# A change to a kernel

A Trainium2 kernel in raw Bass. Each change is traced through the code before it is run; then its result is given, and at the end why.

## The inputs

The reference program's inputs, by name, type and shape:

~~~text
r_item_emb_d128: float32 [2048, 128]
r_item_id: int32 [2048]
r_likes_level: int32 [2048]
r_views_level: int32 [2048]
r_item_seq: int32 [2048, 50]
L0_rec_item_table: float32 [91718, 128]
L0_rec_cate_table: float32 [11, 128]
L0_rec_mm_w: float32 [128, 128]
L0_rec_mm_b: float32 [128]
L0_rec_mm_ln_g: float32 [128]
L0_rec_mm_ln_b: float32 [128]
L0_rec_aw1: float32 [512, 64]
L0_rec_ab1: float32 [64]
L0_rec_aw2: float32 [64, 1]
L0_rec_ab2: float32 [1]
L0_rec_se_w1: float32 [5, 2]
L0_rec_se_b1: float32 [2]
L0_rec_se_w2: float32 [2, 5]
L0_rec_se_b2: float32 [5]
L0_rec_bil_W: float32 [4, 128, 128]
L0_rec_cross_K: float32 [2, 1920, 1920]
L0_rec_cross_bias: float32 [2, 1920]
L0_rec_w1: float32 [1920, 512]
L0_rec_b1: float32 [512]
L0_rec_ln1g: float32 [512]
L0_rec_ln1b: float32 [512]
L0_rec_w2: float32 [512, 256]
L0_rec_b2: float32 [256]
L0_rec_ln2g: float32 [256]
L0_rec_ln2b: float32 [256]
L0_rec_w3: float32 [256, 1]
L0_rec_b3: float32 [1]
~~~

## The kernel

This version passes the check below. Parts that the changes do not touch are left out, as marked.

~~~python
from contextlib import ExitStack
import concourse.bass as bass
from concourse import mybir
ALU = mybir.AluOpType
ACT = mybir.ActivationFunctionType
AX = mybir.AxisListType
F32 = mybir.dt.float32
F32R = mybir.dt.float32r
I32 = mybir.dt.int32
P = 128
EMB = 128
SEQ = 50
# ... lines 13 to 19 stand in the diff
NB = TPC * P
GRP = 10
SUB = 5
NG = SEQ // GRP
KG = 5
# ... lines 25 to 32 stand in the diff
H2 = 256
RING = 4
WRING = 6
LOOK = RING - 1
FINAL = 9
SBUFS = 3
BANKS = 3
# ... lines 40 to 42 left out
DMA = 16
ROWS = {}
_at = 0
for _name, _n in (("mm_b", EMB), ("mm_g", EMB), ("mm_lb", EMB), ("ab1", HID), ("aw2", HID), ("b1", H1),
                  ("b2", H2), ("se_w1", 2 * FIELDS), ("se_b1", 2), ("se_w2", 2 * FIELDS), ("se_b2", FIELDS),
# ... lines 48 to 54 left out
for _name, _n in (("g1", 4), ("lb1", 4), ("g2", 2), ("lb2", 2), ("w3", 2 * TPC * TPC), ("cb", 2 * FEATS), ("ab1t", 1), ("aw2h", 2)):
    COLS[_name] = (_at, _at + _n)
    _at += _n
NCOLS = _at
# ... lines 59 to 73 stand in the diff
        self.fc = TILES[chunk - 1] if chunk else 0
# ... lines 75 to 96 stand in the diff
        plan[fetch].fetch = plan[aim].aim = plan[swing].swing = plan[s - 1].share = plan[s].neg = t
        gate = last + 2 if t < TILES[0] else last + 3
# ... lines 99 to 105 stand in the diff
    ins.then_inc(sem, 1)
    eng.wait_ge(sem, 1).then_inc(sem, -1)
def build(nc, idx_d, table_d, cate_d, embT_d, rows_d, cols_d, mmw_d, aw1_d, bil_d, kx_d, w1_d, w2_d, out_d, ntiles):
    assert sum(TILES) == ntiles
    with ExitStack() as ctx:
# ... lines 111 to 118 left out
        xps = ps("xps", [P, BANKS + 1, 512])
        FCB = BANKS
        mps = xps[:, FCB, :]
        aps = ps("aps", [P, 2 * 512])
        tps = aps[:, 0:SUB * P]
# ... lines 124 to 127 left out
        spare = xps[:, 0:2, :].rearrange("p k n -> p (k n)")
        tps2 = spare[:, 0:SUB * P]
        gps2 = spare[:, SUB * P:(SUB + 1) * P]
        hscore2 = xps[:, 2, 0:GRP]
        x_at = -(-nc.sbuf_base // 32) * 32
        x1f = sb("x1f", [P, TPC, FEATS, P])
        x0f = sb("x0f", [P, TPC, FEATS, P])
# ... lines 135 to 140 left out
        raw = sb("raw", [P, WRING, KG * P])
# ... lines 142 to 161 left out
        cb = tiny[:, 0:2]
# ... lines 163 to 181 left out
        dn = sb("dn", [P, TPC * H1 // P, P])
# ... lines 183 to 209 left out
        def col(name, k, n=1):
            a, _ = COLS[name]
            return cols[:, a + k:a + k + n]
# ... lines 213 to 229 left out
        raw_landed = [sem(f"raw_landed{i}") for i in range(WRING)]
        w_free = sem("w_free")
        x1_free = sem("x1_free")
# ... lines 233 to 239 left out
        x_ready = sem("x_ready")
        x0_free = sem("x0_free")
        bank_free = sem("bank_free")
        mm_done = sem("mm_done")
        xnew_ready = sem("xnew_ready")
# ... lines 245 to 247 left out
        e_landed = [sem(f"e_landed{i}") for i in range(NG)]
# ... lines 249 to 262 left out
        sum_done = sem("sum_done")
        scaled = sem("scaled")
# ... lines 265 to 284 left out
        logits_ready = sem("logits_ready")
        lexp_ready = sem("lexp_ready")
# ... lines 287 to 298 stand in the diff
        raw_final = e[:].rearrange("p s d -> p (s d)")
        hi_final = X1h[:].rearrange("p t f b -> p (t f b)")
        lo_final = X1l[:].rearrange("p t f b -> p (t f b)")
        def raw_slot(w):
            return w % WRING
# ... lines 304 to 307 left out
        def by_tile(x, c):
            return x.rearrange("p (t b) -> p t b", b=P)[:, 0:TILES[c], :]
        def fresh(c, layer, n):
            return (x1f, x0f)[layer][:, 0:TILES[c], n, :]
        def e_sub(t, g, u, s):
            return e[:, groups(t)[g][0] + 2 * s + u, :]
        def landed(t, g):
            if (t, g) == (LAST, NG):
                return e_last, 2 * TAPER[NG][1] * DMA
            less = 2 * TAPER[NG][1] if g == NG - 1 and t >= LAST else 0
# ... lines 318 to 320 left out
        def _(sp):
            sp.dma_start(idx_all[:, 0, :], idx_d[:, 0, :]).then_inc(idx_first, DMA)
            sp.dma_start(idx_all[:, 1:ntiles, :], idx_d[:, 1:ntiles, :]).then_inc(idx_in, DMA)
            sp.dma_start(dn[:].rearrange("p f b -> p (f b)"), embT_d).then_inc(img_in, DMA)
# ... lines 325 to 327 left out
            sp.dma_start(cols[:], cols_d).then_inc(consts_in, DMA)
            sp.dma_start(aw1, aw1_d.rearrange("(q p) n -> p q n", p=P)).then_inc(consts_in, DMA)
# ... lines 330 to 336 stand in the diff
                    sp.wait_ge(e_done, 1)
                    for f in range(ENDING, TOTAL):
                        sp.dma_start(final_slot(raw_final, f), source(f)).then_inc(final_landed, DMA)
                if w >= WRING:
                    sp.wait_ge(w_free, 1).then_inc(w_free, -1)
                src = source(w)
                sp.dma_start(raw[:, raw_slot(w), 0:width(w)], src).then_inc(raw_landed[raw_slot(w)], DMA)
            sp.wait_ge(out_stored, CHUNKS * DMA)
# ... lines 345 to 383 left out
        def _(pe):
            mm = nc.tensor.matmul
# ... lines 386 to 421 left out
            def score(to=hscore, n=SUB):
                pe.wait_ge(hid_ready, 1).then_inc(hid_ready, -1)
                for s in range(n):
                    last = mm(to[:, 2 * s:2 * s + 2], hidT[:, s * P:(s + 1) * P], col("aw2h", 0, 2), start=True, stop=True)
                last.then_inc(score_ready, 1)
            def head_share(t):
# ... lines 428 to 430 left out
                mm(mps[:, P:2 * P], A02[:], tT[:, par, :], start=True, stop=True)
                mm(mps[:, 2 * P:2 * P + 1], tT[:, par, :], avec[:], start=True, stop=True).then_inc(m_ready, 1)
            def tail_turn2(t):
                pe.wait_ge(se_ready, 1).then_inc(se_ready, -1)
                pe.wait_ge(tp2_free, 1).then_inc(tp2_free, -1)
                for f in range(FIELDS):
                    last = nc.tensor.transpose(tps2[:, f * P:(f + 1) * P], S[:, t % SBUFS, f, :], ident[:])
                last.then_inc(tp2_ready, 1)
            def tail_turn(t):
                pe.wait_ge(se_ready, 1).then_inc(se_ready, -1)
                pe.wait_ge(tp_free, 1).then_inc(tp_free, -1)
                for f in range(FIELDS):
                    last = nc.tensor.transpose(tps[:, f * P:(f + 1) * P], S[:, t % SBUFS, f, :], ident[:])
                last.then_inc(tp_ready, 1)
            def tail_bilinear(t):
                pe.wait_ge(seT_ready, 1).then_inc(seT_ready, -1)
                pe.wait_ge(bank4_free, 1).then_inc(bank4_free, -1)
                x = x0f[:, t] if t < TILES[0] else dn
# ... lines 449 to 500 stand in the diff
                    k = kg * KG + i
                    if n == 0:
                        pe.wait_ge(x_ready, 1).then_inc(x_ready, -1)
                    wh, wl = Wh[:, split_slot(w), i * P:(i + 1) * P], Wl[:, low, i * P:(i + 1) * P]
                    m0 = mm(out, wh, Xh[:, 0:T, k, :], start=(k == 0), stop=False)
                    m1 = mm(out, wh, Xl[:, 0:T, k, :], start=False, stop=False)
                    m2 = mm(out, wl, Xh[:, 0:T, k, :], start=False, stop=(k == FEATS - 1))
                    if i == 0:
# ... lines 509 to 516 stand in the diff
                T = TILES[-1]
                for f in range(FINAL):
                    k = FEATS - FINAL + f
                    if b == 0:
                        pe.wait_ge(final_ready, 1).then_inc(final_ready, -1)
                        pe.wait_ge(x_ready, 1).then_inc(x_ready, -1)
                    w = ENDING + f
                    out, xh, xl = xps[:, b, :], X0h[:, b, k, :], X0l[:, b, k, :]
                    mm(out, xh, final_slot(hi_final, w), start=False, stop=False)
                    mm(out, xh, final_slot(lo_final, w), start=False, stop=False)
                    last = mm(out, xl, final_slot(hi_final, w), start=False, stop=(k == FEATS - 1))
                    if k == FEATS - 1:
                        last.then_inc(mm_done, 1)
                    if f == 0 and b > 1:
                        fc_w2(b - 2, b - 2)
# ... lines 532 to 540 stand in the diff
                whole = FEATS - FINAL if c == CHUNKS - 1 else FEATS
                for k, b in [(k, b) for k in range(whole) for b in tiles]:
                    if b == 0:
                        pe.wait_ge(w_ready, 1).then_inc(w_ready, -1)
                        pe.wait_ge(x_ready, 1).then_inc(x_ready, -1)
                    if k == 0 and b < BANKS:
# ... lines 547 to 553 stand in the diff
                    m0 = mm(out, xh, Wh[:, s, 0:H1], start=(k == 0), stop=False)
                    m1 = mm(out, xh, Wl[:, low, 0:H1], start=False, stop=False)
                    m2 = mm(out, xl, Wh[:, s, 0:H1], start=False, stop=(k == FEATS - 1))
                    if b == 0:
                        m0.then_inc(split_free, 1)
                        if c + 1 < CHUNKS and k:
                            m1.then_inc(x0_free, 1)
                    if b == 1:
                        m0.then_inc(w_free, 1)
                    if k == FEATS - 1 and b == 0:
                        m2.then_inc(mm_done, 1)
                if c + 1 < CHUNKS:
                    m2.then_inc(mm_done, 1)
                for b in range(T, BANKS):
                    pe.wait_ge(bank_free, 1).then_inc(bank_free, -1)
            def fc_turn1(j, bank=FCB):
# ... lines 570 to 572 left out
                for k in range(H1 // P):
                    last = nc.tensor.transpose(xps[:, bank, k * P:(k + 1) * P], h1[:, j, k * P:(k + 1) * P], ident[:])
                last.then_inc(fT_ready, 1)
            def fc_w2(j, bank=FCB):
# ... lines 577 to 579 left out
                for k in range(H1 // P):
                    last = mm(xps[:, bank, 0:H2], h1_T(j)[:, k, :], w2[:, k, :], start=(k == 0), stop=(k == H1 // P - 1))
                last.then_inc(fmm_ready, 1)
            def fc_turn2(js, bank=FCB):
# ... lines 584 to 586 left out
                for k in range(H2 // P):
                    for i, j in enumerate(js):
                        at = (len(js) * k + i) * P
                        last = nc.tensor.transpose(xps[:, bank, at:at + P], h2(j)[:, k * P:(k + 1) * P], ident[:])
                last.then_inc(fT_ready, 1)
            def fc_w3(T):
                pe.wait_ge(bank4_free, 1).then_inc(bank4_free, -1)
                for js in pairs(T):
                    pe.wait_ge(g_ready, 1).then_inc(g_ready, -1)
                    for j in js:
                        for k in range(H2 // P):
                            last = mm(mps[0:T, 0:P], col("w3", (k * TPC + j) * TPC, T), g2T([j], k)[:, 0, :],
                                      start=(j == 0 and k == 0), stop=(j == T - 1 and k == H2 // P - 1))
                last.then_inc(logits_ready, 1)
            def opening_step(p):
                if p.summed:
                    pe.wait_ge(hscore_free, 1).then_inc(hscore_free, -1)
                    score(hscore2, groups(p.summed[0])[p.summed[1]][1])
                if p.open:
                    hidden(False, groups(p.open[0])[p.open[1]][1])
                if p.pair is not None:
                    tail_bilinear(p.pair)
                if p.lift is not None:
                    tail_turn2(p.lift)
                if p.grp:
                    transposes(*p.grp, 0)
                    transposes2(*p.grp, p.swing is not None)
                elif p.swing is not None:
                    head_turn()
                if p.share is not None:
# ... lines 617 to 623 stand in the diff
                    hidden()
                if p.pair is not None:
# ... lines 626 to 632 stand in the diff
                    head_turn()
                if T and k == T + 3:
                    fc_turn2(pairs(T)[0])
                if T > 2 and k == T + 4:
# ... lines 637 to 643 stand in the diff
                    head_share(p.share)
                if p.open:
                    score()
                if p.lift is not None:
                    tail_turn(p.lift)
            images()
            pe.wait_ge(ident_ok, 1)
            pe.wait_ge(consts_ok, 1)
            for p in opening:
# ... lines 653 to 658 stand in the diff
                w1_products(c)
            T = TILES[-1]
# ... lines 661 to 672 left out
        def _(act):
            af = nc.scalar.activation
            def done(ins):
                link(act, act_done, ins)
            def images():
                act.wait_ge(img_var, 1).then_inc(img_var, -1)
                af(img_sd, img_mv[:, :, 1], ACT.Sqrt, bias=eps[:]).then_inc(img_sd_ready, 1)
                act.wait_ge(img_norm, 1).then_inc(img_norm, -1)
                flat = dn[:].rearrange("p t n -> p (t n)")
                af(flat, flat, ACT.Gelu).then_inc(img_gelu, 1)
                act.wait_ge(img_gelu, 1).then_inc(img_gelu, -1)
                act.dma_start(img_d.rearrange("t p n -> p t n"), dn[:]).then_inc(img_stored, DMA)
# ... lines 685 to 694 left out
            def copy_eT2(swing, n):
                act.wait_ge(tp2_ready, 1).then_inc(tp2_ready, -1)
                act.wait_ge(eT_free, 1).then_inc(eT_free, -1)
                if swing is not None:
                    af(tT[:, swing % 2, :], gps2, ACT.Copy).then_inc(tT_ready, 1)
                done(af(eT[:, 1, 0:n * P], tps2[:, 0:n * P], ACT.Copy))
                act.sem_inc(tp2_free, 1)
                act.sem_inc(eT_ready, 1)
            def copy_tT(t):
                act.wait_ge(tp_ready, 1).then_inc(tp_ready, -1)
                done(af(tT[:, t % 2, :], gps, ACT.Copy))
                act.sem_inc(tp_free, 1)
                act.sem_inc(tT_ready, 1)
            def exps(t, g):
                first, n = groups(t)[g]
                act.wait_ge(sc_ready, 1).then_inc(sc_ready, -1)
                if g:
                    af(corr[:, g:g + 1], nmax[:, g - 1:g], ACT.Exp, scale=-1.0, bias=nmax[:, g:g + 1])
                done(af(pw[:, g % 2, 0:2 * n], sc[:, first:first + 2 * n], ACT.Exp, bias=nmax[:, g:g + 1], accum_out=gsum[:, g:g + 1]))
                act.sem_inc(p_ready, 1)
            def weigh(t, g):
                first, n = groups(t)[g]
                for s in range(2 * n):
                    x = e[:, first + s, :]
                    last = af(x, x, ACT.Copy, scale=pw[:, g % 2, s:s + 1])
                last.then_inc(weighed, 1)
            def tail_gate():
                act.wait_ge(gate_ready, 1).then_inc(gate_ready, -1)
                af(g5[:], g5[:], ACT.Exp, scale=-1.0).then_inc(gexp_ready, 1)
# ... lines 724 to 736 stand in the diff
            def tail_store(t):
                act.wait_ge(dn_full, 1).then_inc(dn_full, -1)
                act.dma_start(dnn_d[t], dn[:, 0:FEATS, :]).then_inc(dnn_stored, DMA)
# ... lines 740 to 746 stand in the diff
                if w == ENDING:
                    act.wait_ge(final_landed, FINAL * DMA)
                af(final_slot(hi_final, w), final_slot(raw_final, w), ACT.Copy).then_inc(hi_done, 1)
            def rows_load(c):
                act.wait_ge(x1_free, 1).then_inc(x1_free, -1)
                act.wait_ge(dnn_stored, DMA * (BASE[c] + TILES[c] - TILES[0]))
                for i, (a, b) in enumerate(LOADS):
                    act.dma_start(x1f[:, 0:TILES[c], a:b, :],
                                  dnn_d[BASE[c]:BASE[c] + TILES[c], :, a:b, :].rearrange("t p f b -> p t f b")).then_inc(rows_landed[i], DMA)
            def r_hi(c, k):
# ... lines 757 to 759 left out
                act.wait_ge(x0_free, 1).then_inc(x0_free, -1)
                T = TILES[c]
                af(X0h[:, 0:T, k, :], x1f[:, 0:T, k, :], ACT.Copy).then_inc(hi_done, 1)
            def x_hi(c, layer, n):
                act.wait_ge(xnew_ready, 1).then_inc(xnew_ready, -1)
                Xh = X1h if layer == 0 else X0h
                af(Xh[:, 0:TILES[c], n, :], fresh(c, layer, n), ACT.Copy).then_inc(xhi_done, 1)
            def fc_sd(T):
                act.wait_ge(fvar_ready, 1).then_inc(fvar_ready, -1)
                af(fsd[:, 0:T], fmv[:, 0:T, 1], ACT.Sqrt, bias=eps[:]).then_inc(fsd_ready, 1)
            def fc_sd1(j):
                act.wait_ge(fvar_ready, 1).then_inc(fvar_ready, -1)
                af(fsd[:, j:j + 1], fmv[:, j, 1:2], ACT.Sqrt, bias=eps[:]).then_inc(fsd_ready, 1)
            def fc_gelu1(j, bank=FCB):
                act.wait_ge(fT_ready, 1).then_inc(fT_ready, -1)
                for k in range(H1 // P):
                    last = af(h1_T(j)[:, k, :], xps[:, bank, k * P:(k + 1) * P], ACT.Gelu, scale=col("g1", k), bias=col("lb1", k))
# ... lines 777 to 780 left out
            def fc_gelu2(js, bank=FCB):
                act.wait_ge(fT_ready, 1).then_inc(fT_ready, -1)
                n = len(js)
                for k in range(H2 // P):
                    last = af(g2T(js, k), xps[:, bank, n * k * P:n * (k + 1) * P].rearrange("p (t b) -> p t b", t=n),
                              ACT.Gelu, scale=col("g2", k), bias=col("lb2", k))
# ... lines 787 to 790 left out
            def fc_exp(c):
# ... lines 792 to 795 left out
                done(af(probs[0:T, :], mps[0:T, 0:P], ACT.Exp, scale=-1.0, bias=neg_b3[0:T, :]))
# ... lines 797 to 799 left out
                act.wait_ge(probs_ready, 1).then_inc(probs_ready, -1)
                act.dma_start(out_d[BASE[c]:BASE[c] + TILES[c], :], probs[0:TILES[c], :]).then_inc(out_stored, DMA)
# ... lines 802 to 809 stand in the diff
                if p.lift is not None:
                    tail_copy(p.lift, opened=True)
                if p.grp:
                    n = groups(p.grp[0])[p.grp[1]][1]
                    copy_eT(0, n)
                    copy_eT2(p.swing, n)
                elif p.swing is not None:
# ... lines 817 to 820 left out
                if p.gate is not None:
                    tail_gate()
            def step(p):
                c, k, T = p.chunk, p.k, p.fc
                if c and k == 0:
                    r_hi(c, FEATS - 1)
                if T and k == T + 6:
                    fc_exp(c - 1)
                if T and k == T + 7:
# ... lines 830 to 848 stand in the diff
                    copy_eT(1)
                elif p.swing is not None:
                    copy_tT(p.swing)
                if T and k == T + 3:
# ... lines 853 to 867 stand in the diff
                            final_hi(f)
# ... lines 869 to 877 left out
            act.wait_ge(consts_ok, 1).then_inc(consts_ok, -1)
# ... lines 879 to 884 stand in the diff
                w1_stage(c)
# ... lines 886 to 903 left out
            fc_exp(CHUNKS - 1)
            fc_out(CHUNKS - 1)
        @block.vector
        def _(dve):
            v = nc.vector
            def done(ins):
                link(dve, dve_done, ins)
            def images():
# ... lines 912 to 929 left out
                v.tensor_tensor(dn[:], dn[:], wide(2), ALU.add).then_inc(img_norm, 1)
# ... lines 931 to 951 left out
            def times_target(t, n=SUB):
                par = t % 2
                dve.wait_ge(eT_ready, 2).then_inc(eT_ready, -2)
                if n == SUB:
                    v.tensor_tensor(teT[:].rearrange("p u (s b) -> p (u s) b", b=P), eT[:].rearrange("p u (s b) -> p (u s) b", b=P),
                                    tT[:, par:par + 1, :].to_broadcast([P, GRP, P]), ALU.mult).then_inc(te_ready, 1)
# ... lines 958 to 968 left out
            def softmax_max(t, g, scores=hscore):
                par = t % 2
                first, n = groups(t)[g]
# ... lines 972 to 979 left out
                v.tensor_scalar(nmax[:, g:g + 1], gmax[:], -1.0, before, ALU.mult, ALU.min).then_inc(sc_ready, 1)
# ... lines 981 to 989 left out
            def history(t, g):
                par = t % 2
                softmax_sum(t, g)
                first, n = groups(t)[g]
                dve.wait_ge(weighed, 1).then_inc(weighed, -1)
                x = e[:, first:first + 2 * n, :].rearrange("p s d -> p d s")
                done(v.tensor_reduce(hist[:] if g else acc[:, par, :], x, AX.X, ALU.add))
                dve.sem_inc(e_free, 1)
                if g:
                    done(v.scalar_tensor_tensor(out=acc[:, par, :], in0=acc[:, par, :], scalar=corr[:, g:g + 1],
                                                in1=hist[:], op0=ALU.mult, op1=ALU.add))
            def tail_fold(t):
                b = t % SBUFS
                done(v.tensor_scalar(S[:, b, 4, :], acc[:, t % 2, :], rinv[:], None, ALU.mult))
                done(v.tensor_reduce(z5[:, FIELDS - 1:FIELDS], S[:, b, FIELDS - 1, :], AX.X, ALU.add))
                last_w1 = row("se_w1").rearrange("p (j f) -> p j f", j=2)[:, :, FIELDS - 1]
                done(v.scalar_tensor_tensor(out=se2[:], in0=last_w1, scalar=z5[:, FIELDS - 1:FIELDS], in1=separt[:, t % 2, :],
                                            op0=ALU.mult, op1=ALU.add))
                w2v = row("se_w2").rearrange("p (f j) -> p f j", j=2)
                done(v.scalar_tensor_tensor(out=se10[:].rearrange("p (f j) -> p f j", j=2),
                                            in0=se2[:].rearrange("p (o j) -> p o j", o=1).to_broadcast([P, FIELDS, 2]),
                                            scalar=0.0, in1=w2v, op0=ALU.max, op1=ALU.mult))
                done(v.tensor_reduce(g5[:], se10[:].rearrange("p (f j) -> p f j", j=2), AX.X, ALU.add))
                done(v.tensor_tensor(g5[:], g5[:], row("se_b2"), ALU.add))
                dve.sem_inc(gate_ready, 1)
            def tail_gate_apply(t):
                b = t % SBUFS
                dve.wait_ge(gexp_ready, 1).then_inc(gexp_ready, -1)
                done(v.tensor_scalar(g5[:], g5[:], 1.0, None, ALU.add))
                done(v.reciprocal(g5[:], g5[:]))
                done(v.tensor_tensor(S[:, b, :, :], S[:, b, :, :],
                                     g5[:].rearrange("p (f o) -> p f o", o=1).to_broadcast([P, FIELDS, EMB]), ALU.mult))
                dve.sem_inc(se_ready, 1)
# ... lines 1023 to 1029 stand in the diff
                    n = FIELDS - 1 - i
                    v.tensor_tensor(x[:, at:at + n, :], x[:, i + 1:FIELDS, :],
                                    mps[:, i * P:(i + 1) * P].rearrange("p (o b) -> p o b", o=1).to_broadcast([P, n, P]),
                                    ALU.mult).then_inc(dve_done, 1)
                    at += n
                dve.wait_ge(dve_done, 4).then_inc(dve_done, -4)
# ... lines 1036 to 1042 stand in the diff
                dve.wait_ge(hi_done, 1).then_inc(hi_done, -1)
                v.tensor_tensor(Wl[:, rs, 0:n], raw[:, rs, 0:n], Wh[:, slot, 0:n].bitcast(F32),
                                ALU.subtract).then_inc(lo_done, 1)
# ... lines 1046 to 1052 left out
            def r_lo(c, k):
                T = TILES[c]
# ... lines 1055 to 1091 stand in the diff
                dve.sem_inc(bank_free, 1)
                if layer == 1:
                    done(v.tensor_tensor(xn, xn, X1h[:, 0:T, n, :].bitcast(F32), ALU.add))
                    done(v.tensor_tensor(xn, xn, X1l[:, 0:T, n, :].bitcast(F32), ALU.add))
                dve.sem_inc(xnew_ready, 1)
# ... lines 1097 to 1113 stand in the diff
                done(v.bn_aggr(fmv[:, j, :], fstats[:]))
            def fc_rstd(T):
                dve.wait_ge(fsd_ready, 1).then_inc(fsd_ready, -1)
                done(v.reciprocal(frstd[:, 0:T], fsd[:, 0:T]))
            def fc_norm(j, x):
                return v.tensor_scalar(x, x, fmv[:, j, 0:1], frstd[:, j:j + 1], ALU.subtract, ALU.mult)
# ... lines 1120 to 1123 left out
            def fc_bias2(j, bank=FCB):
                dve.wait_ge(fmm_ready, 1).then_inc(fmm_ready, -1)
                done(v.tensor_tensor(h2(j), xps[:, bank, 0:H2], row("b2"), ALU.add))
# ... lines 1127 to 1134 left out
            def fc_probs(c):
                x = probs[0:TILES[c], :]
                dve.wait_ge(lexp_ready, 1).then_inc(lexp_ready, -1)
                done(v.tensor_scalar(x, x, 1.0, None, ALU.add))
                v.reciprocal(x, x).then_inc(probs_ready, 1)
            def h1_bias(b):
                done(v.tensor_tensor(h1[:, b, :], xps[:, b, :], row("b1"), ALU.add))
                dve.sem_inc(bank_free if b < BANKS else bank4_free, 1)
            def h1_rest(c):
                dve.wait_ge(mm_done, 1).then_inc(mm_done, -1)
                for b in range(1, TILES[c]):
                    h1_bias(b)
                if TILES[c] < BANKS:
                    dve.sem_inc(bank_free, BANKS - TILES[c])
            def opening_step(p):
                if p.neg is not None:
# ... lines 1151 to 1153 left out
                if p.open:
                    hidden_max(p.open[0], groups(p.open[0])[p.open[1]][1])
                if p.grp:
                    times_target(p.grp[0], groups(p.grp[0])[p.grp[1]][1])
                if p.pair is not None:
                    tail_pairs(p.pair)
                for q in p.sums:
                    history(*q)
                if p.fold is not None:
                    tail_fold(p.fold)
                if p.gate is not None:
                    tail_gate_apply(p.gate)
                if p.aim is not None:
# ... lines 1167 to 1191 stand in the diff
                if p.open:
                    hidden_max(p.open[0])
                if p.summed:
# ... lines 1195 to 1210 stand in the diff
                    tail_gate_apply(p.gate)
                if p.fold is not None:
                    tail_fold(p.fold)
                if p.aim is not None:
                    head_aim(p.aim)
                if T and k == 0:
                    for j in range(T):
                        fc_stats(j, h1[:, j, :])
# ... lines 1219 to 1225 left out
            def w1_stage(c):
                for k in range(FEATS):
                    if k == 0:
                        x_sum(c, 1, FEATS - 1)
                        x_scale(c, 1, FEATS - 1)
                        x_end(c, 1, FEATS - 1)
                    if k == FEATS - 1 and c + 1 < CHUNKS:
                        dve.wait_ge(mm_done, 1).then_inc(mm_done, -1)
                        h1_bias(0)
                    unit(c, BLOCKS + k)
                    unit_out(c, BLOCKS + k)
                    if k == 0:
                        x_lo(c, 1, FEATS - 1)
                    if c == CHUNKS - 1:
# ... lines 1240 to 1244 left out
            dve.sem_inc(bank_free, BANKS)
# ... lines 1246 to 1249 left out
            done(v.tensor_tensor(A02[:, 0:HID], aw1[:, 0, :], aw1[:, 2, :], ALU.add))
            done(v.tensor_copy(A02[:, HID:2 * HID], A02[:, 0:HID]))
            part = x1f[:, 0, 2, 0:HID]
            done(v.tensor_tensor(part, A02[:, 0:HID], row("aw2"), ALU.mult))
            done(v.tensor_reduce(avec[:], part, AX.X, ALU.add))
            done(v.tensor_tensor(part, row("ab1"), row("aw2"), ALU.mult))
            done(v.tensor_reduce(aconst[:], part, AX.X, ALU.add))
            done(v.tensor_tensor(aconst[:], aconst[:], row("ab2"), ALU.add))
            done(v.tensor_scalar(neg_b3, row("b3"), -1.0, None, ALU.mult))
            done(v.tensor_scalar(row("se_w1"), row("se_w1"), 1.0 / EMB, None, ALU.mult))
            done(v.tensor_copy(A3[:], aw1[:, 3, :]))
            done(v.tensor_tensor(A12[:], aw1[:, 1, :], aw1[:, 2, :], ALU.subtract))
            done(v.tensor_scalar(col("cb", 0, FEATS), col("cb", 0, FEATS), 1.0, None, ALU.add))
            dve.sem_inc(consts_ok, 2)
            dve.wait_ge(idx_first, DMA)
            dve.wait_ge(idx_in, DMA)
# ... lines 1266 to 1271 stand in the diff
                w1_stage(c)
            c, T = CHUNKS - 1, TILES[-1]
# ... lines 1274 to 1276 left out
            def stats1(j):
                dve.wait_ge(mm_done, 1).then_inc(mm_done, -1)
# ... lines 1279 to 1303 left out
            if T < BANKS:
                dve.sem_inc(bank_free, BANKS - T)
# ... lines 1306 to 1349 left out
~~~

## The check

Each version is built for the chip and then run in the instruction-level simulator with its race detector on. The run must end, and the outputs must be finite and agree with the reference within bounds. A version can fail by a data race, a semaphore race, a deadlock, NaN or inf, wrong values, a read of memory that it has not written, or a refusal by the build. The simulator fills memory that was never written with NaN and refuses most reads of bytes that still belong to an earlier tile.

## Change 1, to the kernel above

~~~diff
--- before.py
+++ after.py
@@ -13,7 +13,7 @@
 HID = 64
 FIELDS = 5
 FEATS = FIELDS + FIELDS * (FIELDS - 1) // 2
-TILES = (2, 4, 4, 4, 2)
+TILES = (4, 4, 4, 4)
 CHUNKS = len(TILES)
 BASE = tuple(sum(TILES[:c]) for c in range(CHUNKS))
 TPC = max(TILES)
@@ -25,8 +25,9 @@
 UNITS = FEATS // KG
 EVEN = tuple((g * GRP, SUB) for g in range(NG))
 TAPER = EVEN[:NG - 1] + (((NG - 1) * GRP, 3), ((NG - 1) * GRP + 6, 2))
-LAST = TILES[0] - 1
-AHEAD = TILES[0] + TILES[1]
+OPEN = 2
+LAST = OPEN - 1
+AHEAD = TILES[0] + 1
 def groups(t):
     return TAPER if t == LAST else EVEN
 H1 = 512
@@ -59,15 +60,21 @@
 BLOCKS = 2 * FEATS * UNITS
 STREAM = BLOCKS + FEATS
 STEPS = 2 * FEATS
+PRE = FEATS * UNITS
+EARLY = ([g for g in range(NG)], [NG + 1 + g for g in range(NG)])
 GROUP_STEPS = {
     4: [[1 + 6 * j + g for g in range(NG)] for j in range(4)],
     3: [[1 + 8 * j + g + g // 3 for g in range(NG)] for j in range(3)],
     2: [[1 + 12 * j + 2 * g for g in range(NG)] for j in range(2)],
 }
 class Step:
-    def __init__(self, chunk, k):
-        self.chunk, self.k = chunk, k
+    def __init__(self, chunk, k, early=False):
+        self.chunk, self.k, self.early = chunk, k, early
         self.layer, self.n = (None, None) if chunk is None else divmod(k, FEATS)
+        self.first = -1 if early else 0 if chunk == 0 and self.layer == 0 else None
+        self.prev = None
+        if chunk is not None:
+            self.prev = (chunk, self.layer, self.n - 1) if self.n else (chunk, 0, FEATS - 1) if self.layer else None
         self.grp = self.open = self.summed = None
         self.fetch = self.aim = self.swing = self.share = self.neg = None
         self.fold = self.gate = self.lift = self.pair = None
@@ -75,22 +82,25 @@
         self.sums = []
 def make_plan():
     lead = 3
-    open_steps = lead + sum(len(groups(t)) for t in range(TILES[0])) + 4
+    open_steps = lead + sum(len(groups(t)) for t in range(OPEN)) + 4
+    early_steps = open_steps + FEATS
     plan = [Step(None, k) for k in range(open_steps)]
+    plan += [Step(0, k, True) for k in range(FEATS)]
     for c in range(CHUNKS):
         plan += [Step(c, k) for k in range(STEPS)]
     where = []
-    for j in range(TILES[0]):
+    for j in range(OPEN):
         where.append([lead + NG * j + g for g in range(len(groups(j)))])
+    where += [[open_steps + k for k in ks] for ks in EARLY]
     for c in range(1, CHUNKS):
-        at = open_steps + STEPS * (c - 1)
+        at = early_steps + STEPS * (c - 1)
         where += [[at + k for k in ks] for ks in GROUP_STEPS[TILES[c]]]
     for t, ks in enumerate(where):
         for g, k in enumerate(ks):
             plan[k].grp = plan[k + 1].open = plan[k + 2].summed = (t, g)
             plan[k + 3 if (t, g) == (LAST, len(ks) - 2) else k + 2].sums.append((t, g))
         s, last = ks[0], ks[-1]
-        if t < TILES[0]:
+        if t < OPEN:
             fetch, aim, swing = max(s - 5, 0), s - 3, s - 2
         else:
             fetch, aim, swing = s - 6, s - 4, s - 1
@@ -99,7 +109,7 @@
         plan[last + 2].fold = plan[gate].gate = plan[gate + 1].lift = plan[gate + 2].pair = t
         if t >= SBUFS:
             assert fetch > where[t - SBUFS][-1] + (5 if where[t - SBUFS][-1] >= open_steps else 4)
-    return plan[:open_steps], [plan[open_steps + STEPS * c:open_steps + STEPS * (c + 1)] for c in range(CHUNKS)]
+    return plan[:open_steps], plan[open_steps:early_steps], [plan[early_steps + STEPS * c:early_steps + STEPS * (c + 1)] for c in range(CHUNKS)]
 LOADS = ((0, 8), (8, FEATS))
 SPLITS = {4: (0, 1), 5: (2, 3), 6: (4,), 7: (5,), 8: (6,), 9: (7,), 10: (8, 9), 11: (10,), 12: (11,), 13: (12,), 14: (13,)}
 def link(eng, sem, ins):
@@ -287,12 +297,12 @@
         probs_ready = sem("probs_ready")
         out_stored = sem("out_stored")
         NCONST = 4
-        opening, chunks = make_plan()
-        TOTAL = CHUNKS * STREAM
+        opening, early, chunks = make_plan()
+        TOTAL = PRE + CHUNKS * STREAM
         def finals(k):
             return [ENDING + f for f in range(FINAL) if 1 + f // 2 == k]
         def width(w):
-            return KG * P if w % STREAM < BLOCKS else H1
+            return KG * P if w < PRE or (w - PRE) % STREAM < BLOCKS else H1
         ENDING = TOTAL - FINAL
         def final_slot(x, w):
             return x[:, (w - ENDING) * H1:(w - ENDING + 1) * H1]
@@ -330,7 +340,7 @@
             sp.dma_start(bil[:], bil_d.rearrange("i d e -> d i e")).then_inc(late_in, DMA)
             sp.dma_start(w2[:], w2_d.rearrange("(k p) n -> p k n", p=P)).then_inc(late_in, DMA)
             def source(w):
-                b = w % STREAM
+                b = w if w < PRE else (w - PRE) % STREAM
                 return kx_d[b] if b < BLOCKS else w1_d[(b - BLOCKS) * P:(b - BLOCKS + 1) * P, :]
             for w in range(ENDING):
                 if w == TOTAL - STREAM + 2 * WRING:
@@ -449,52 +459,36 @@
                 for i in range(4):
                     last = mm(mps[:, i * P:(i + 1) * P], bil[:, i, :], x[:, i, :], start=True, stop=True)
                 last.then_inc(m_ready, 1)
-            def first_products(layer, n, kg):
-                x, T = (x0f, x1f)[layer], TILES[0]
-                out = by_tile(xps[:, n % BANKS, :], 0)
+            def first_products(a, n, kg):
+                out = xps[:, n % BANKS, 0:2 * P].rearrange("p (t b) -> p t b", b=P)
                 if kg == 0:
                     pe.wait_ge(bank_free, 1).then_inc(bank_free, -1)
-                w = (layer * FEATS + n) * UNITS + kg
+                w = (0 if a == 0 else PRE) + n * UNITS + kg
                 rs = raw_slot(w)
                 pe.wait_ge(raw_landed[rs], DMA).then_inc(raw_landed[rs], -DMA)
                 for i in range(KG):
                     k = kg * KG + i
                     if n == 0:
                         pe.wait_ge(x_ready, 1).then_inc(x_ready, -1)
-                    last = mm(out, raw[:, rs, i * P:(i + 1) * P], x[:, 0:T, k, :], start=(k == 0), stop=(k == FEATS - 1))
+                    last = mm(out, raw[:, rs, i * P:(i + 1) * P], x0f[:, a:a + 2, k, :], start=(k == 0), stop=(k == FEATS - 1))
                     if i == 0 and w:
                         last.then_inc(w_free, 1)
                 if kg == UNITS - 1:
                     last.then_inc(mm_done, 1)
-            def first_w1():
-                T = TILES[0]
-                assert 1 < T < BANKS
-                for k in range(FEATS):
-                    w = BLOCKS + k
-                    rs = raw_slot(w)
-                    pe.wait_ge(raw_landed[rs], DMA).then_inc(raw_landed[rs], -DMA)
-                    pe.wait_ge(x_ready, 1).then_inc(x_ready, -1)
-                    for b in range(T):
-                        if k == 0:
-                            pe.wait_ge(bank_free, 1).then_inc(bank_free, -1)
-                        last = mm(xps[:, b, :], x0f[:, b, k, :], raw[:, rs, 0:H1], start=(k == 0), stop=(k == FEATS - 1))
-                        if b == 0:
-                            last.then_inc(w_free, 1)
-                        if b == 1 and k < FEATS - 1:
-                            last.then_inc(x0_free, 1)
-                last.then_inc(mm_done, 2)
-                for b in range(T, BANKS):
-                    pe.wait_ge(bank_free, 1).then_inc(bank_free, -1)
-            def products(c, layer, n, kg):
-                if c == 0:
-                    first_products(layer, n, kg)
+            def products(p, kg):
+                if p.early:
+                    first_products(0, p.n, kg)
                     return
+                if p.chunk == 0 and p.layer == 0:
+                    first_products(2, p.n, kg)
+                    return
+                c, layer, n = p.chunk, p.layer, p.n
                 Xh, Xl = (X0h, X0l) if layer == 0 else (X1h, X1l)
                 T = TILES[c]
                 out = by_tile(xps[:, n % BANKS, :], c)
                 if kg == 0:
                     pe.wait_ge(bank_free, 1).then_inc(bank_free, -1)
-                w = c * STREAM + (layer * FEATS + n) * UNITS + kg
+                w = PRE + c * STREAM + (layer * FEATS + n) * UNITS + kg
                 low = raw_slot(w)
                 pe.wait_ge(w_ready, 1).then_inc(w_ready, -1)
                 for i in range(KG):
@@ -509,8 +503,7 @@
                         m0.then_inc(split_free, 1)
                         if c and layer == 0 and n == 0 and kg == 0:
                             m1.then_inc(x0_free, 1)
-                        if w:
-                            m2.then_inc(w_free, 1)
+                        m2.then_inc(w_free, 1)
                 if kg == UNITS - 1:
                     m2.then_inc(mm_done, 1)
             def final_products(b):
@@ -532,9 +525,6 @@
                     if f == 5 and b:
                         fc_turn1(b - 1, b - 1)
             def w1_products(c):
-                if c == 0:
-                    first_w1()
-                    return
                 T = TILES[c]
                 assert T > 1
                 tiles = [b for b in (0, 1, 3, 2) if b < T]
@@ -547,7 +537,7 @@
                         pe.wait_ge(bank_free, 1).then_inc(bank_free, -1)
                     elif k == 0:
                         pe.wait_ge(bank4_free, 1).then_inc(bank4_free, -1)
-                    w = c * STREAM + BLOCKS + k
+                    w = PRE + c * STREAM + BLOCKS + k
                     s, low = split_slot(w), raw_slot(w)
                     out = xps[:, b, :]
                     xh, xl = X0h[:, b, k, :], X0l[:, b, k, :]
@@ -617,7 +607,7 @@
                     head_share(p.share)
             def step(p):
                 T, k = p.fc, p.k
-                products(p.chunk, p.layer, p.n, 0)
+                products(p, 0)
                 if T and 2 <= k < T + 2:
                     fc_turn1(k - 2)
                 if p.open:
@@ -626,7 +616,7 @@
                     tail_bilinear(p.pair)
                 if p.grp:
                     transposes(*p.grp, 0)
-                products(p.chunk, p.layer, p.n, 1)
+                products(p, 1)
                 if p.grp:
                     transposes(*p.grp, 1)
                 elif p.swing is not None:
@@ -637,7 +627,7 @@
                     fc_turn2(pairs(T)[1])
                 if T and k == T + 5:
                     fc_w3(T)
-                products(p.chunk, p.layer, p.n, 2)
+                products(p, 2)
                 if T and 2 <= k < T + 2:
                     fc_w2(k - 2)
                 if p.share is not None:
@@ -653,6 +643,8 @@
                 if p.lift == 0:
                     pe.wait_ge(late_in, 2 * DMA)
                 opening_step(p)
+            for p in early:
+                step(p)
             for c in range(CHUNKS):
                 for p in chunks[c]:
                     step(p)
@@ -724,13 +716,14 @@
             def tail_copy(t, opened=False):
                 if t > TILES[0]:
                     act.wait_ge(dnn_stored, DMA * (t - TILES[0]))
+                x = x0f[:, t, 0:FIELDS, :] if t < TILES[0] else dn[:, 0:FIELDS, :]
                 if opened:
                     act.wait_ge(tp2_ready, 1).then_inc(tp2_ready, -1)
-                    done(af(x0f[:, t, 0:FIELDS, :].rearrange("p s b -> p (s b)"), tps2, ACT.Copy))
+                    done(af(x.rearrange("p s b -> p (s b)"), tps2, ACT.Copy))
                     act.sem_inc(tp2_free, 1)
                 else:
                     act.wait_ge(tp_ready, 1).then_inc(tp_ready, -1)
-                    done(af(dn[:, 0:FIELDS, :].rearrange("p s b -> p (s b)"), tps, ACT.Copy))
+                    done(af(x.rearrange("p s b -> p (s b)"), tps, ACT.Copy))
                     act.sem_inc(tp_free, 1)
                 act.sem_inc(S_free, 1)
                 act.sem_inc(seT_ready, 1)
@@ -740,7 +733,7 @@
             def w_hi(w):
                 rs, n = raw_slot(w), width(w)
                 act.wait_ge(raw_landed[rs], DMA).then_inc(raw_landed[rs], -DMA)
-                if w >= STREAM + LOOK:
+                if w >= 2 * PRE + LOOK:
                     act.wait_ge(split_free, 1).then_inc(split_free, -1)
                 af(Wh[:, split_slot(w), 0:n], raw[:, rs, 0:n], ACT.Copy).then_inc(hi_done, 1)
             def final_hi(w):
@@ -802,8 +795,8 @@
             def load_table(func):
                 done(af(warm, eps[:], func))
             def unit(c, b):
-                if STREAM <= c * STREAM + b + LOOK < ENDING:
-                    w_hi(c * STREAM + b + LOOK)
+                if 2 * PRE <= PRE + c * STREAM + b + LOOK < ENDING:
+                    w_hi(PRE + c * STREAM + b + LOOK)
             def opening_step(p):
                 if p.fetch is not None:
                     head_fetch(p.fetch)
@@ -830,19 +823,21 @@
                     fc_out(c - 1)
                 if p.pair is not None:
                     tail_copy(p.pair)
-                unit(c, 3 * k)
+                if not p.early:
+                    unit(c, 3 * k)
                 if p.fetch is not None:
                     head_fetch(p.fetch)
                 if p.summed:
                     exps(*p.summed)
                     weigh(*p.summed)
-                if c and (p.n or p.layer):
-                    x_hi(*((c, p.layer, p.n - 1) if p.n else (c, 0, FEATS - 1)))
+                if p.prev and not p.early:
+                    x_hi(*p.prev)
                 if p.grp:
                     copy_eT(0)
                 if p.gate is not None:
                     tail_gate()
-                unit(c, 3 * k + 1)
+                if not p.early:
+                    unit(c, 3 * k + 1)
                 if T and 2 <= k < T + 2:
                     fc_gelu1(k - 2)
                 if p.grp:
@@ -853,15 +848,16 @@
                     fc_gelu2(pairs(T)[0])
                 if T > 2 and k == T + 4:
                     fc_gelu2(pairs(T)[1])
-                unit(c, 3 * k + 2)
-                if p.pair is not None:
+                if not p.early:
+                    unit(c, 3 * k + 2)
+                if p.pair is not None and p.pair >= TILES[0]:
                     tail_store(p.pair)
                 if T and k in (1, T + 2):
                     fc_sd(T)
             def w1_stage(c):
                 for k in range(FEATS):
                     unit(c, BLOCKS + k)
-                    if c and k == 0:
+                    if k == 0:
                         x_hi(c, 1, FEATS - 1)
                     if c == CHUNKS - 1:
                         for f in finals(k):
@@ -879,6 +875,8 @@
             images()
             for p in opening:
                 opening_step(p)
+            for p in early:
+                step(p)
             for c in range(CHUNKS):
                 for p in chunks[c]:
                     step(p)
@@ -1023,7 +1021,7 @@
             def tail_pairs(t):
                 x = x0f[:, t] if t < TILES[0] else dn
                 dve.wait_ge(m_ready, 1).then_inc(m_ready, -1)
-                if t == LAST:
+                if t in (1, 3):
                     dve.sem_inc(x_ready, FIELDS)
                 at = FIELDS
                 for i in range(4):
@@ -1036,7 +1034,7 @@
                 dve.sem_inc(bank4_free, 1)
                 if t >= TILES[0]:
                     dve.sem_inc(dn_full, 1)
-                elif t == LAST:
+                elif t in (1, 3):
                     dve.sem_inc(x_ready, FEATS - FIELDS)
             def w_lo(w):
                 rs, slot, n = raw_slot(w), split_slot(w), width(w)
@@ -1055,37 +1053,33 @@
                 dve.wait_ge(hi_done, 1).then_inc(hi_done, -1)
                 v.tensor_tensor(X0l[:, 0:T, k, :], x1f[:, 0:T, k, :], X0h[:, 0:T, k, :].bitcast(F32),
                                 ALU.subtract).then_inc(x_ready, 1)
-            def first_scale(layer, n):
-                T = TILES[0]
+            def first_scale(a, n):
                 dve.wait_ge(mm_done, 1).then_inc(mm_done, -1)
-                v.scalar_tensor_tensor(out=(x1f, x0f)[layer][:, 0:T, n, :], in0=by_tile(xps[:, n % BANKS, :], 0),
-                                       scalar=col("cb", layer * FEATS + n), in1=x0f[:, 0:T, n, :], op0=ALU.add, op1=ALU.mult).then_inc(scaled, 1)
-            def first_end(layer, n):
-                T = TILES[0]
+                v.scalar_tensor_tensor(out=x1f[:, a:a + 2, n, :], in0=xps[:, n % BANKS, 0:2 * P].rearrange("p (t b) -> p t b", b=P),
+                                       scalar=col("cb", n), in1=x0f[:, a:a + 2, n, :], op0=ALU.add, op1=ALU.mult).then_inc(scaled, 1)
+            def first_end(a, n):
                 dve.wait_ge(scaled, 1).then_inc(scaled, -1)
                 dve.sem_inc(bank_free, 1)
-                if layer == 1:
-                    done(v.tensor_tensor(x0f[:, 0:T, n, :], x0f[:, 0:T, n, :], x1f[:, 0:T, n, :], ALU.add))
-                dve.sem_inc(x_ready, 1)
-                if layer == 1 and n == FEATS - 1:
-                    dve.sem_inc(x1_free, 1)
+                if a:
+                    dve.sem_inc(xnew_ready, 1)
             def x_sum(c, layer, n):
+                T = TILES[c]
                 if c == 0:
                     return
-                T = TILES[c]
                 v.tensor_tensor(fresh(c, layer, n), X0h[:, 0:T, n, :].bitcast(F32), X0l[:, 0:T, n, :].bitcast(F32),
                                 ALU.add).then_inc(sum_done, 1)
             def x_scale(c, layer, n):
-                if c == 0:
-                    first_scale(layer, n)
+                if (c, layer) == (0, 0):
+                    first_scale(2, n)
                     return
-                dve.wait_ge(sum_done, 1).then_inc(sum_done, -1)
+                if c:
+                    dve.wait_ge(sum_done, 1).then_inc(sum_done, -1)
                 dve.wait_ge(mm_done, 1).then_inc(mm_done, -1)
                 v.scalar_tensor_tensor(out=fresh(c, layer, n), in0=by_tile(xps[:, n % BANKS, :], c), scalar=col("cb", layer * FEATS + n),
                                        in1=fresh(c, layer, n), op0=ALU.add, op1=ALU.mult).then_inc(scaled, 1)
             def x_end(c, layer, n):
-                if c == 0:
-                    first_end(layer, n)
+                if (c, layer) == (0, 0):
+                    first_end(2, n)
                     return
                 T, xn = TILES[c], fresh(c, layer, n)
                 dve.wait_ge(scaled, 1).then_inc(scaled, -1)
@@ -1097,17 +1091,15 @@
                 if layer == 1 and n == FEATS - 1 and c + 1 < CHUNKS:
                     dve.sem_inc(x1_free, 1)
             def x_lo(c, layer, n):
-                if c == 0:
-                    return
                 T = TILES[c]
                 Xh, Xl = (X1h, X1l) if layer == 0 else (X0h, X0l)
                 dve.wait_ge(xhi_done, 1).then_inc(xhi_done, -1)
                 v.tensor_tensor(Xl[:, 0:T, n, :], fresh(c, layer, n), Xh[:, 0:T, n, :].bitcast(F32), ALU.subtract).then_inc(x_ready, 1)
             def unit(c, b):
-                if STREAM <= c * STREAM + b + LOOK < ENDING:
-                    w_lo(c * STREAM + b + LOOK)
+                if 2 * PRE <= PRE + c * STREAM + b + LOOK < ENDING:
+                    w_lo(PRE + c * STREAM + b + LOOK)
             def unit_out(c, b):
-                if STREAM <= c * STREAM + b + LOOK < ENDING:
+                if 2 * PRE <= PRE + c * STREAM + b + LOOK < ENDING:
                     w_out()
             def fc_stats(j, x):
                 done(v.bn_stats(fstats[:], x))
@@ -1167,25 +1159,34 @@
                     head_aim(p.aim)
             def step(p):
                 c, k, T = p.chunk, p.k, p.fc
-                prev = (c, p.layer, p.n - 1) if p.n else (c, 0, FEATS - 1) if p.layer else None
                 if c and k == 0:
                     r_lo(c, FEATS - 1)
-                if prev:
-                    x_sum(*prev)
+                if p.prev and not p.early:
+                    x_sum(*p.prev)
                 if p.summed:
                     softmax_max(*p.summed)
                 if T and k == 0:
                     h1_rest(c - 1)
-                unit(c, 3 * k)
-                if prev:
-                    x_scale(*prev)
-                unit_out(c, 3 * k)
+                if not p.early:
+                    unit(c, 3 * k)
+                if p.early and k:
+                    first_scale(0, k - 1)
+                elif p.first == 0 and k == 0:
+                    first_scale(0, FEATS - 1)
+                elif p.prev:
+                    x_scale(*p.prev)
+                if not p.early:
+                    unit_out(c, 3 * k)
                 if T and 3 <= k < T + 3:
                     fc_bias2(k - 3)
                 if p.neg is not None:
                     head_neg(p.neg)
-                if prev:
-                    x_end(*prev)
+                if p.early and k:
+                    first_end(0, k - 1)
+                elif p.first == 0 and k == 0:
+                    first_end(0, FEATS - 1)
+                elif p.prev:
+                    x_end(*p.prev)
                 if T and k == T + 2:
                     fc_stats(T - 1, h2(T - 1))
                     dve.sem_inc(fvar_ready, 1)
@@ -1195,16 +1196,18 @@
                     history(*p.summed)
                     if p.summed == (ntiles - 1, NG - 1):
                         dve.sem_inc(e_done, 1)
-                unit(c, 3 * k + 1)
-                if prev:
-                    x_lo(*prev)
-                unit_out(c, 3 * k + 1)
+                if not p.early:
+                    unit(c, 3 * k + 1)
+                    if p.prev:
+                        x_lo(*p.prev)
+                    unit_out(c, 3 * k + 1)
                 if p.pair is not None:
                     tail_pairs(p.pair)
                 if p.grp:
                     times_target(p.grp[0])
-                unit(c, 3 * k + 2)
-                unit_out(c, 3 * k + 2)
+                if not p.early:
+                    unit(c, 3 * k + 2)
+                    unit_out(c, 3 * k + 2)
                 if T and k == T + 6:
                     fc_probs(c - 1)
                 if p.gate is not None:
@@ -1266,6 +1269,8 @@
             images()
             for p in opening:
                 opening_step(p)
+            for p in early:
+                step(p)
             for c in range(CHUNKS):
                 for p in chunks[c]:
                     step(p)
~~~

### Trace

1. Hunks in order.
   - TILES becomes (4, 4, 4, 4): CHUNKS 4, TPC still 4, sum still 16.
   - OPEN = 2, LAST = 1, AHEAD = 5.
   - PRE = 45 and EARLY are added. Step gains `early`, `first`, `prev`.
   - make_plan gets 15 early steps between the opening and chunk 0, and places tiles 2 and 3 there.
   - TOTAL, width and source are shifted by PRE (`raw` ring, `raw_landed`, `w_free`).
   - PE: `first_products(a, n, kg)` handles two tiles at a time; `first_w1` goes; layer 1 and W1 of chunk 0 take the split path (X1h, X0h, Wh, Wl, `split_free`, `x_ready`).
   - Act: `tail_copy` targets x0f or dn; `w_hi` starts at w = 90; early steps skip units and `x_hi`; stores only for tiles from 4.
   - DVE: `tail_pairs` signals at tiles 1 and 3; `first_scale`/`first_end` work by half; step has early branches.
   - All three engines run `for p in early: step(p)`.

2. Plan numbers. The opening has 3 + 5 + 6 + 4 = 18 steps, so early is plan 18 to 32 and chunk 0 starts at 33. Tile 0 has groups at 3 to 7, tile 1 at 8 to 13, tile 2 at 18 to 22, tile 3 at 24 to 28, tile 4 at 34 to 38. Tile 1: fold 15, gate 15, lift 16, pair 17, all inside the opening. The SBUFS assert: t = 3 has fetch 18 > 7 + 4; t = 4 has 28 > 13 + 4; t = 5 has 34 > 22 + 5; t = 6 has 40 > 28 + 5. Building the plan raises nothing.

3. Does the weight stream stay aligned? Early reads w = 0 to 44, chunk 0 layer 0 reads 45 to 89, and layer 1 starts at PRE + 15·3 = 90 = 2·PRE. `unit(0, 42)` produces w = 45 + 42 + 3 = 90, so the split path begins exactly where it is needed. `source(45)` gives block 0 again, which is right for tiles 2 and 3. PE increments `w_free` once for each w from 1, and the copy for w needs w − 5 of them. The counts close.

4. Could Act's first wait on `raw_landed[0]` (w = 90, chunk 0 k = 14) take the landing of w = 84, which belongs to PE? PE consumes 84 in `products(p, 0)` of k = 13 and issues `transposes(*p.grp, 1)` after `products(p, 1)`. Tile 6 has a group at k = 13, so Act's `copy_eT(1)` there follows the decrement. The copy for 90 itself waits for PE at 85. That order holds.

5. `x_ready`: DVE adds 15 at tile 1 and PE's early n = 0 takes 15; DVE adds 15 at tile 3 and chunk 0 n = 0 takes 15; `x_lo(0, 0, n)` adds 15 for layer 1 and `x_lo(0, 1, n)` 15 for W1. One incrementing engine and matching totals. `x0_free` gets 14 from chunk 0's W1 and one from chunk 1's first product, against 15 `r_hi`. These balance too.

6. Arithmetic of chunk 0: layer 0 writes x1f from x0f with `col("cb", n)`, which had 1 added; layer 1 scales x0f with `col("cb", FEATS + n)` and adds X1h and X1l. `first_scale(0, 14)` runs at chunk 0 k = 0, ahead of `first_scale(2, 0)` at k = 1, matching PE's bank order. Finite and correct as far as the printed lines go.

7. Now the tail of tiles 2 and 3, which used to run in opening-style steps only when t < TILES[0]. The unchanged line is `gate = last + 2 if t < TILES[0] else last + 3`, then `plan[last + 2].fold = plan[gate].gate = ... = t`. The diff changed the neighbouring test to `if t < OPEN:` but this line is outside every hunk. With TILES[0] = 4, tile 2 has last = 22, so fold = 24 and gate = 24: the same step, early k = 6. Tile 3 has fold = gate = 30, early k = 12.

8. Question: does `step` accept fold and gate of one tile in one step? The DVE `opening_step` has `if p.fold is not None: tail_fold(p.fold)` first and `if p.gate is not None: tail_gate_apply(p.gate)` after it. The DVE `step` has the reverse: `tail_gate_apply(p.gate)` and only then `if p.fold is not None: tail_fold(p.fold)`. That order suits gate = last + 3, where the fold lies one step earlier. Early steps run through `step`.

9. Follow early k = 6 (tile 2).
   - DVE reaches `tail_gate_apply(2)`: `dve.wait_ge(gexp_ready, 1)`.
   - `gexp_ready` is incremented by Act's `tail_gate`, after `act.wait_ge(gate_ready, 1)`.
   - `gate_ready` is incremented at the end of `tail_fold`: `dve.sem_inc(gate_ready, 1)`, which for tile 2 stands later in DVE's own program.

   Are there spare counts? `tail_fold` ran for tiles 0 and 1 in the opening, giving two `gate_ready`; Act's two `tail_gate` calls took both, and the two `gexp_ready` were taken by `tail_gate_apply(0)` and `(1)`. Both semaphores stand at 0. DVE waits for Act, Act waits for a DVE increment behind the blocked wait. The Trainium skill's overview page says each engine has its own instruction stream and the engines synchronize only through semaphores, so nothing else can release it.

10. Does anything stop the run sooner? Before early k = 6 the new work is the opening's earlier fetch, aim, swing and share for tile 2 (at plan 12, 14, 17 and 17) and early steps 0 to 5. At 17 PE issues `tail_bilinear(1)`, then `head_turn`, then `head_share(2)`; DVE runs `tail_pairs(1)` there and `head_neg(2)` at 18, so `m_ready` is taken in the order given. Banks 0 to 2 alias `tps2`, `gps2`, `hscore2`: PE's first early product waits on `x_ready`, raised by DVE at step 17 after the last opening softmax at 15, and `tail_bilinear(1)` waited on `seT_ready` after Act's read of `tps2`. The first early writes into x1f[:, 0:2] are DVE's, after its own constant setup. Users of AHEAD and the overlays at `x_at` are in left-out lines and are not judged.

11. Remaining places, briefly. The last chunk now has four tiles, and the closing code is mostly left out; the printed part (`b > 1`, `h1_bias` choosing `bank4_free`) handles b = 3. It lies beyond the stall in any case. `tail_store` and `dn_full` agree, both from tile 4.

12. Weighing: the stream, ring and handshake counts balance; the fault is the stale `t < TILES[0]` in the gate line, which puts gate and fold of tiles 2 and 3 into one `step` whose DVE order is gate first. It holds on every schedule, since it is program order on one engine. Forecast: DVE and Act wait on each other at early step 6, and the run never ends.

Verdict before the run: it deadlocks (chance of passing: 3 in 100).

### Result

The version deadlocked.

~~~text
DeadlockException: Deadlock detected!
simulate(): machine quiescent with 5 timeline(s) still parked — deadlock:
  Core 0: ACT waits for DVE, DVE waits for ACT.
  Core 0: ACT is stuck at I-13881 (EventSemaphore, just before kernel.py:715): gate_ready (Sem176) is 0 and must be >= 1. DVE I-18185 (EventSemaphore, just before kernel.py:1058) would add 1, but comes 22 instructions after I-18163, where DVE is stuck; 13 more instructions would add to it.
  Core 0: DVE is stuck at I-18163 (EventSemaphore, just before kernel.py:954): eT_ready (Sem156) is 1 and must be >= 2. ACT I-13888 (EventSemaphore, just before kernel.py:684) would add 1, but comes 7 instructions after I-13881, where ACT is stuck; 128 more instructions would add to it.
  Core 0: PL is stuck at I-1673 (EventSemaphore, just before kernel.py:363): e_free (Sem163) is 0 and must be >= 1. DVE I-18215 (EventSemaphore, just before kernel.py:1029) would add 1, but comes 52 instructions after I-18163, where DVE is stuck; 64 more instructions would add to it.
  Core 0: SP is stuck at I-113 (EventSemaphore, just before kernel.py:353): w_free (Sem125) is 0 and must be >= 1. PE I-4459 (Matmult, kernel.py:473) would add 1, but comes 17 instructions after I-4441, where PE is stuck; 433 more instructions would add to it.
  Core 0: PE is stuck at I-4441 (EventSemaphore, just before kernel.py:426): te_ready (Sem158) is 0 and must be >= 1. DVE I-18164 (TensorTensor, kernel.py:954) would add 1, but comes 1 instruction after I-18163, where DVE is stuck; 64 more instructions would add to it.
~~~

## Trying a fix

Steps 7 to 9 found the stale gate line. DVE parks sooner than step 9 says: `eT_ready` is 1 of 2 in `times_target`, because tile 3's first group shares plan step 24. Act's `copy_eT(1)` follows its `gate_ready` wait. Tile 2 needs a later gate; tile 3 needs fold first.

~~~diff
--- before.py
+++ after.py
@@ -106,5 +106,5 @@
             fetch, aim, swing = s - 6, s - 4, s - 1
         plan[fetch].fetch = plan[aim].aim = plan[swing].swing = plan[s - 1].share = plan[s].neg = t
-        gate = last + 2 if t < TILES[0] else last + 3
+        gate = last + 2 if t < OPEN or t == TILES[0] - 1 else last + 3
         plan[last + 2].fold = plan[gate].gate = plan[gate + 1].lift = plan[gate + 2].pair = t
         if t >= SBUFS:
@@ -1211,8 +1211,8 @@
                 if T and k == T + 6:
                     fc_probs(c - 1)
+                if p.fold is not None:
+                    tail_fold(p.fold)
                 if p.gate is not None:
                     tail_gate_apply(p.gate)
-                if p.fold is not None:
-                    tail_fold(p.fold)
                 if p.aim is not None:
                     head_aim(p.aim)
~~~

Tile 2 folds at 24 and gates at 25. Tile 3 keeps both at 30, a step without a group. Gating it at 31 would put its pair at 33, where PE's `products(p, 0)` waits for `x_ready` ahead of `tail_bilinear(3)`: a second deadlock. No other step holds fold and gate together. The main risk is in left-out lines: overlays on the four-tile buffers, `AHEAD`, and the closing code for four tiles. Chance of passing: 62 in 100.

The patched version passed the check.

The pass confirms the two hunks together, tile 3's fold and gate in one step included; neither hunk was tried alone, and the patched version was not run on a chip. The patch cures the fault, at the price of tile 2's gate, lift and pair one step later. "No other step holds fold and gate together" is false: tiles 0 and 1 share theirs in the opening; within `step` it holds. The left-out lines named in the forecast caused no failure.

## Why change 1 failed

The deciding rule is program order: each engine issues its semaphore waits in the order of its code, so an increment behind a blocked wait cannot come until that wait is met. Here Act's `tail_gate` and DVE's `times_target` each waited for an increment that stood behind the other's wait. In the older kernel `TILES[0]` was 2, so tiles gated at last + 2 ran only in `opening_step`, which copies both halves before `tail_gate` and folds before gating. The overview page has engines synchronize only through semaphores, so a chip would hang too.

The trace in hindsight. Step 7 decided it: the stale gate line and the step (24, early k = 6) are right.

Step 9 is false where it says "DVE reaches `tail_gate_apply(2)`": `times_target` comes earlier in `step`. Step 2 had printed that tile 3's first group is at 24, but the trace did not join the two.

The gate-before-fold order of steps 8 and 12 is real but comes second; the patched version reverses it. With the swap alone, tile 2 would still deadlock (not run).

Steps 10 and 11 set aside left-out lines. The first result shows that Act and DVE got to early k = 6; the patched version went through the last chunk as well and passed.

To carry over. When work moves from one step routine to another, place all events sharing a step in each engine's own order, and check every threshold that used the old tile count, including lines outside the diff.
